# A change to a kernel

A Trainium2 kernel in raw Bass. Each change is traced through the code before it is run; then its result is given, and at the end why.

## The inputs

From the reference program:

~~~python
kernel_name = 'mk_early_fusion_embed_d2_tok_img1024_r4_2883b9'
~~~

The reference program's inputs, by name, type and shape:

~~~text
x: float32 [32, 96, 96, 3]
x_txt: int32 [32, 32]
L0_tok_W_proj: float32 [256, 768]
L0_tok_b_proj: float32 [256]
L0_tok_pos_emb: float32 [36, 256]
L0_txt_weights: float32 [1026, 256]
L0_attn_ln_gamma: float32 [256]
L0_attn_ln_beta: float32 [256]
L0_attn_Wq: float32 [32, 32]
L0_attn_bq: float32 [32]
L0_attn_Wk: float32 [32, 32]
L0_attn_bk: float32 [32]
L0_attn_Wv: float32 [32, 32]
L0_attn_bv: float32 [32]
L0_attn_Wp: float32 [32, 32]
L0_attn_u_bias: float32 [8, 32]
L0_attn_v_bias: float32 [8, 32]
L0_attn_Wo: float32 [256, 256]
L0_attn_bo: float32 [256]
L0_ffn_w1: float32 [1024, 256]
L0_ffn_conv_w: float32 [1024, 1, 3]
L0_ffn_conv_b: float32 [1024]
L0_ffn_w2: float32 [256, 1024]
L1_attn_qkv_w: float32 [48, 256]
L1_attn_qkv_b: float32 [48]
L1_attn_proj_w: float32 [256, 256]
L1_attn_proj_b: float32 [256]
L1_ffn_Wr: float32 [8, 256]
L1_ffn_br: float32 [8]
L1_ffn_W1: float32 [8, 1024, 256]
L1_ffn_b1: float32 [8, 1024]
L1_ffn_W2: float32 [8, 256, 1024]
L1_ffn_b2: float32 [8, 256]
~~~

## The kernel

This version passes the check below. Parts that the changes do not touch are left out, as marked.

~~~python
import numpy as np
import concourse.bass as bass
from concourse import mybir
from contextlib import ExitStack
F32 = mybir.dt.float32
BF16 = mybir.dt.bfloat16
I32 = mybir.dt.int32
U32 = mybir.dt.uint32
ALU = mybir.AluOpType
ACT = mybir.ActivationFunctionType
AX = mybir.AxisListType
RED = bass.bass_isa.ReduceOp
P = 128
B, S_IMG, S_TXT = 32, 36, 32
S = S_IMG + S_TXT
NTOK = B * S
D = 256
C = D // P
TILES = NTOK // P
# ... lines 20 to 41 left out
E = 8
MAX_TILES = (NTOK + E * (P - 1)) // P
DOWN_AFTER = 4
EPS = 1e-5
MAGIC = 1.5 * 2.0 ** 23
# ... lines 47 to 65 left out
def program(nc, a, out):
    ctx = ExitStack()
    with ctx:
        def sb(name, shape, dt=F32):
            return ctx.enter_context(nc.sbuf_tensor(name, shape, dt))
# ... lines 71 to 73 left out
        hT_t = sb("hT", [P, C * NTOK])
        yT_t = sb("yT", [P, C * NTOK])
# ... lines 76 to 130 left out
        r = Region(yT_t, 0, C * NTOK)
        tok_i = r.take([NTXT], I32, TAB)
# ... lines 133 to 152 left out
        qstep = sb("qstep", [P, TILES])
        qinv = sb("qinv", [P, TILES])
        r = Region(tm_t, 0, TILES * D)
        kbd = [r.take([C, HC * S]) for _ in range(DEEP)]
        qu = [r.take([C, S]) for _ in range(DEEP)]
        yst = [r.take([C, S]) for _ in range(DEEP)]
        qv = r.take([C, S])
        ctxn = r.take([H, DH], parts=S)
        ctxT = r.take([C, S])
        r = last_experts()
        pbd = r.take([C, HC * SP1])
        posp = [r.take([C, HC * SP1], parts=S) for _ in range(2)]
        poss = [r.take([C, HC * S], parts=S) for _ in range(2)]
        sx = [r.take([H, S], parts=S) for _ in range(2)]
        pr = [r.take([H, S], parts=S) for _ in range(2)]
        prT = r.take([H, S], parts=S)
        vaug = [r.take([H, DH + 1], parts=S) for _ in range(2)]
        rz = r.take([H], parts=S)
        mx = [r.take([H], parts=S) for _ in range(2)]
        r = Region(moe_w, DIAG_SLOT * WE, (DIAG_SLOT + 1) * WE)
        pe_bd = r.take([C, HC * SP1])
        wp_bd = r.take([P])
        r = last_experts()
        sv = [r.take([FJ, GN]) for _ in range(2)]
        si = r.take([FJ, GN], BF16)
        uu = [r.take([GB, S + 2]) for _ in range(len(UP_BANKS))]
        tt = {j: r.take([GB, S]) for j in range(FJ) if j not in PE_CHUNKS}
        am = [r.take([GN]) for _ in range(2)]
        r = Region(moe_w, DIAG_SLOT * WE, (DIAG_SLOT + 1) * WE)
        diag = r.take([len(PE_CHUNKS), 3, P])
        mr = [r.take([GN]) for _ in range(2)]
        mi = [r.take([GN]) for _ in range(2)]
        fo = [r.take([C, GN]) for _ in range(2)]
        ziT = yT_t[:, 0:NTOK].bitcast(BF16).rearrange("p (c n) -> p c n", c=C)
        rsb = yT_t[:, NTOK:2 * NTOK]
        wqkv = sb("wqkv", [P, C * 3 * HS])
        wqkv_v = wqkv[:, :].rearrange("p (c n) -> p c n", c=C)
        bq1 = sb("bq1", [HS, 1])
        bk1 = sb("bk1", [HS, 1])
        bv1 = sb("bv1", [S, HS])
        pj = sb("pj", [HS, D])
        pjb = sb("pjb", [P, C])
        cmask = sb("cmask", [S, S])
        pj_raw = carve_pj = Region(moe_w, RAW_SLOT * WE, (RAW_SLOT + 1) * WE).take([D, NREP], parts=HS)
        r = Region(tm_t, 0, TILES * D)
        y7 = [r.take([C, GN]) for _ in range(2)]
        q7 = [r.take([GN], parts=HS) for _ in range(2)]
        k7 = [r.take([GN], parts=HS) for _ in range(2)]
        v7 = [r.take([GB, HS], parts=S) for _ in range(2)]
        w7 = [r.take([GB, S], parts=S) for _ in range(2)]
        o7 = [r.take([GN], parts=HS) for _ in range(2)]
        wr = sb("wr", [P, C * E])
        br = sb("br", [P, E])
        lg = sb("lg", [P, TILES * E])
        lgv = lg[:, :].rearrange("p (t e) -> p t e", e=E)
        z3 = hT_t[:, :].rearrange("p (t d) -> p t d", t=TILES)
        r = Region(yT_t, 0, C * NTOK)
        zTs = [r.take([C, 2 * P]) for _ in range(2)]
        oh = r.take([TILES, E])
        ohb = r.take([TILES, E], BF16)
        rt = r.take([TILES, E])
        rcol = r.take([TILES])
        rev = r.take([E])
        thr = r.take([E, TILES])
        cmp_ = r.take([E, TILES])
        cntp = r.take([E])
        cntb = r.take([E], BF16)
        nt = r.take([E])
        tend = r.take([E])
        tst = r.take([E])
        it24 = r.take([MAX_TILES, E])
        te = r.take([MAX_TILES])
        triu = r.take([P], BF16)
# ... lines 226 to 231 stand in the diff
        r = Region(yT_t, 0, C * NTOK)
        xt = [r.take([D]) for _ in range(2)]
        xT = [r.take([D]) for _ in range(2)]
        h1 = r.take([FF])
        hTm = r.take([FJ, P])
        ysb = [r.take([D]) for _ in range(2)]
        b1s = [r.take([FJ]) for _ in range(2)]
        GATH = 6
        fg = z3
        ps = ctx.enter_context(nc.psum_tensor("ps", [P, 8, PSUM_W], F32))
        scr = [nc.dram_tensor(f"shift{i}", [H, S * SP1], F32, kind="Internal").ap() for i in range(2)]
        xs = nc.dram_tensor("sorted_rows", [MAX_TILES * P, D], F32, kind="Internal").ap()
        ys = nc.dram_tensor("sorted_out", [MAX_TILES * P, D], F32, kind="Internal").ap()
        (pool_past, sync_past, ld_emb, ld_txt, ld_ln, ld_at, ld_w12, ld_ff, ld_a1, ld_pj, ld_rt, ld_b2, ld_pe, ld_moe, ld_moe5, ld_moe467,
         consts, iotas, txt_step, posb_ok, emb_mm, emb_out, txt_mm, txt_out,
         ln_staged, ln_tokps, ln_tok, ln_bn, ln_ba, ln_mv, ln_ve, ln_rstd, ln_z, ln_zT, ln_out,
         q_z, q_amax, q_step, q_inv, q_mul, q_diag, q_bps,
         wq_abs, wq_sum, wq_mean, wq_inv, wq_a, wq_b, wq_done, pj_done) = [sem(n) for n in (
             "pool_past sync_past ld_emb ld_txt ld_ln ld_at ld_w12 ld_ff ld_a1 ld_pj ld_rt ld_b2 ld_pe ld_moe ld_moe5 ld_moe467 "
             "consts iotas txt_step posb_ok emb_mm emb_out txt_mm txt_out "
             "ln_staged ln_tokps ln_tok ln_bn ln_ba ln_mv ln_ve ln_rstd ln_z ln_zT ln_out "
             "q_z q_amax q_step q_inv q_mul q_diag q_bps "
             "wq_abs wq_sum wq_mean wq_inv wq_a wq_b wq_done pj_done").split()]
        (at_bias, at_pbps, at_pbd, at_y, at_qkps, at_qkv, at_vps, at_v, at_posps, at_posp, at_cps, at_s, at_mx,
         at_sub, at_p, at_pTps, at_pT, at_ctxps, at_rz, at_ctx, at_ctxTps, at_ctxT, at_wops, at_res, at_ones) = [
             sem(n) for n in (
                 "at_bias at_pbps at_pbd at_y at_qkps at_qkv at_vps at_v at_posps at_posp at_cps at_s at_mx "
                 "at_sub at_p at_pTps at_pT at_ctxps at_rz at_ctx at_ctxTps at_ctxT at_wops at_res at_ones").split()]
        (ff_pad, ff_diag, ff_cv, ff_mm, ff_u, ff_t1, ff_t2, ff_t3, ff_s, ff_am, ff_red, ff_mr, ff_mi, ff_mul, ff_si, ff_ops,
         ff_fo, ff_fo_free, ff_res) = [sem(n) for n in (
             "ff_pad ff_diag ff_cv ff_mm ff_u ff_t1 ff_t2 ff_t3 ff_s ff_am ff_red ff_mr ff_mi ff_mul ff_si ff_ops "
             "ff_fo ff_fo_free ff_res").split()]
        (a1_y, a1_qps, a1_kps, a1_q, a1_k, a1_vps, a1_v, a1_wps, a1_w, a1_ops, a1_o, a1_pps, a1_res) = [
            sem(n) for n in (
                "a1_y a1_qps a1_kps a1_q a1_k a1_vps a1_v a1_wps a1_w a1_ops a1_o a1_pps a1_res").split()]
        (z_kept, rt_c, rt_lgps, rt_lg, rt_step, rt_cntps, rt_pos, rt_te, rt_pps, rt_cb, sc_zero, sc_rows,
         mo_b1, mo_xTps, mo_xT, mo_h1ps, mo_h1a, mo_h1b, mo_hTps, mo_hTa, mo_hTb, mo_yps, mo_y,
         fin_add, fin_out, st_zero) = [
            sem(n) for n in (
                "z_kept rt_c rt_lgps rt_lg rt_step rt_cntps rt_pos rt_te rt_pps rt_cb sc_zero sc_rows "
                "mo_b1 mo_xTps mo_xT mo_h1ps mo_h1a mo_h1b mo_hTps mo_hTa mo_hTb mo_yps mo_y "
                "fin_add fin_out st_zero").split()]
        ld_patch = [sem(f"ld_patch{i}") for i in range(EG)]
        at_out = [sem(f"at_out{i}") for i in range(2)]
        at_in = [sem(f"at_in{i}") for i in range(2)]
        mo_xin = [sem(f"mo_xin{i}") for i in range(2)]
        mo_yout = [sem(f"mo_yout{i}") for i in range(2)]
        fin_in = [sem(f"fin_in{i}") for i in range(GATH)]
        block = ctx.enter_context(nc.Block())
        def tokps(par):
            return ps[:, par, :]
        def zTps(par):
            return ps[:, 2 + par, :]
        def pairs_then_last(e, step, last):
            step(0, 0, 2)
            step(1, 1, 2)
            with e.Fori(1, PAIRS // 2) as i:
                step(2 * i, 0, 2)
                step(2 * i + 1, 1, 2)
            last(PAIRS, 0, 1)
        def on_pe(g, j):
            return g * len(PE_CHUNKS) + sum(c <= j for c in PE_CHUNKS)
        def on_dve(g, j):
            return g * (FJ - len(PE_CHUNKS)) + sum(c <= j for c in range(FJ) if c not in PE_CHUNKS)
        def batches(e, part, order):
            def step(i, q):
                for name, lag in order:
                    b, turn = DEEP * i + q - lag, (DEEP // 2) * i + (q - lag) // 2
                    if not isinstance(b, int) or 0 <= b < B:
                        part[name](b, (q - lag) % DEEP, turn)
            for s in range(2 * DEEP):
                step(s // DEEP, s % DEEP)
            with e.Fori(2, B // DEEP) as i:
                for q in range(DEEP):
                    step(i, q)
            for s in range(B, B + LAG):
                step(s // DEEP, s % DEEP)
        @block.sync
        def _(sp):
            sp.dma_start(wproj, a["w_proj"]).then_inc(ld_emb, 16)
            for g in range(EG):
                sp.dma_start(patches[:, g], a["patches"][:, g]).then_inc(ld_patch[g], 16)
                if g == 0:
                    sp.dma_start(posb, a["pos"]).then_inc(ld_emb, 16)
                    sp.dma_start(bproj[:, :], a["b_proj"]).then_inc(ld_emb, 16)
            sp.dma_start(w1raw, a["w1"]).then_inc(ld_w12, 16)
            sp.dma_start(w2raw, a["w2"]).then_inc(ld_w12, 16)
            for t, n in ((gamma, "gamma"), (beta, "beta")):
                sp.dma_start(t[:, :], a[n]).then_inc(ld_ln, 16)
            for t, n in ((bqu, "u_bias"), (bqv, "v_bias"), (wsum[:, 0:1], "bq"), (bk0, "bk"), (bv0, "bv"),
                         (bo0, "bo"), (wq_bd, "wq"), (wk_bd, "wk"), (wv_bd, "wv"), (wo, "wo")):
                sp.dma_start(t[:, :], a[n]).then_inc(ld_at, 16)
            for t, n in ((convw, "conv_w"), (convb, "conv_b")):
                sp.dma_start(t[:, :], a[n]).then_inc(ld_ff, 16)
            for t, n in ((wqkv, "wqkv"), (bq1, "bq1"), (bk1, "bk1"), (bv1, "bv1"), (pjb, "pjb")):
                sp.dma_start(t[:, :], a[n]).then_inc(ld_a1, 16)
            for t, n in ((wr, "wr"), (br, "br"), (b1, "b1")):
                sp.dma_start(t[:, :], a[n]).then_inc(ld_rt, 16)
            for e in range(W_EARLY):
                sp.dma_start(moe_w[:, e * WE:(e + 1) * WE], a["moe_w"][:, e]).then_inc(ld_moe, 16)
            def scores_back(b, q, turn):
                par = q % 2
                wait(sp, at_s, b - 1)
                sp.sem_inc(sync_past, 1)
                sp.wait_ge(at_out[par], 16 * turn + 16)
                sp.dma_start(poss[par].rearrange("p a (h c) -> p (a h) c", c=S),
                             scr[par][:, S:S + S * S].rearrange("h (i c) -> i h c", c=S)).then_inc(at_in[par], 16)
            def scores_out(b, q, turn):
                par = q % 2
                wait(sp, at_in[par], 16 * turn)
                sp.sem_inc(sync_past, 1)
                sp.wait_ge(at_posp, b + 1)
                sp.dma_start(scr[par].rearrange("h (i c) -> i h c", c=SP1),
                             posp[par].rearrange("p a (h c) -> p (a h) c", c=SP1)).then_inc(at_out[par], 16)
            batches(sp, {"back": scores_back, "out": scores_out}, [("back", 2), ("out", 1)])
# ... lines 347 to 355 stand in the diff
            sp.wait_ge(ff_res, GROUPS)
            for e in (DIAG_SLOT, *range(RAW_SLOT + 1, E)):
                sp.dma_start(moe_w[:, e * WE:(e + 1) * WE], a["moe_w"][:, e]).then_inc(ld_moe467, 16)
            sp.dma_start(b2[:, :], a["b2"]).then_inc(ld_b2, 16)
            def rows_in(i, par):
                wait(sp, mo_xTps, i - 1)
                sp.dma_start(xt[par], xs[bass.ds(i * P, P), :]).then_inc(mo_xin[par], 16)
            def rows_out(i, par):
                sp.wait_ge(mo_y, i + 1)
                sp.dma_start(ys[bass.ds(i * P, P), :], ysb[par]).then_inc(mo_yout[par], 16)
            sp.wait_ge(sc_rows, 16 * TILES)
            rows_in(0, 0)
            rows_in(1, 1)
            with sp.Fori(0, MAX_TILES // 2 - 1) as i:
                for par in range(2):
                    rows_in(2 * i + 2 + par, par)
                    rows_out(2 * i + par, par)
            rows_out(MAX_TILES - 2, 0)
            rows_out(MAX_TILES - 1, 1)
            for t in range(TILES):
                sp.wait_ge(fin_add, t + 1)
                sp.dma_start(out[t * P:(t + 1) * P, :], tm[:, t]).then_inc(fin_out, 16)
            sp.wait_ge(fin_out, 16 * TILES)
        @block.gpsimd
        def _(gp):
            gp.iota(gidx, [[1, NTXT]], base=0, channel_multiplier=0,
                    allow_small_or_imprecise_dtypes=True).then_inc(iotas, 1)
            gp.iota(base.rearrange("p (b s) -> p b s", b=B), [[S_TXT, B], [0, S_TXT]], base=0,
                    channel_multiplier=0, allow_small_or_imprecise_dtypes=True).then_inc(iotas, 1)
            gp.iota(pid[:, :], [[0, 1]], base=0, channel_multiplier=1,
                    allow_small_or_imprecise_dtypes=True).then_inc(iotas, 1)
            gp.memset(ident[:, :], 0.0).then_inc(consts, 1)
            gp.memset(onesf[:, :], 1.0).then_inc(consts, 1)
            gp.memset(neg_half[:, :], -0.5).then_inc(consts, 1)
            gp.memset(hmask[:, :], 1.0).then_inc(consts, 1)
            gp.memset(cmask[:, :], 1.0).then_inc(consts, 1)
            gp.wait_ge(consts, 5)
            gp.affine_select(out=ident[:, :], in_=ident[:, :], compare_op=ALU.not_equal, fill=1.0,
                             base=0, pattern=[[-1, P]], channel_multiplier=1).then_inc(consts, 1)
            gp.affine_select(out=cmask[:, :], in_=cmask[:, :], compare_op=ALU.is_ge, fill=0.0,
                             base=0, pattern=[[1, S]], channel_multiplier=-1).then_inc(consts, 1)
            gp.affine_select(out=hmask[:, :], in_=hmask[:, :], compare_op=ALU.is_ge, fill=0.0,
                             base=0, pattern=[[-DH, HC]], channel_multiplier=1).then_inc(consts, 1)
            gp.wait_ge(consts, 8)
            gp.affine_select(out=hmask[:, :], in_=hmask[:, :], compare_op=ALU.is_ge, fill=0.0,
                             base=DH - 1, pattern=[[DH, HC]], channel_multiplier=-1).then_inc(consts, 1)
            gp.tensor_copy(identb[:, :], ident[:, :]).then_inc(consts, 1)
            def past(gp):
                gp.sem_inc(pool_past, 1)
            def ln_rstd_all(k):
                for part, (lo, hi) in enumerate(PARTS):
                    n = 2 * k + part + 1
                    gp.wait_ge(ln_mv, n)
                    if k == 0:
                        gp.tensor_scalar(ve[:, lo:hi], var[:, lo:hi], 1.0 + EPS, EPS * EPS,
                                         ALU.mult, ALU.add).then_inc(ln_ve, 1)
                    else:
                        gp.tensor_scalar(ve[:, lo:hi], var[:, lo:hi], EPS, None, ALU.add).then_inc(ln_ve, 1)
                    gp.wait_ge(ln_ve, n)
                    gp.tensor_tensor(rstd[:, lo:hi], ve[:, lo:hi], neg_half[:, lo:hi], ALU.pow).then_inc(ln_rstd, 1)
            ln_rstd_all(0)
            for par in range(2):
                gp.memset(vaug[par][:, :, DH:DH + 1], 1.0).then_inc(at_ones, 1)
            def y_slice(b, q, turn):
                wait(gp, at_vps, b - 3)
                gp.tensor_copy(yst[q], yT[:, :, bass.ds(b * S, S)]).then_inc(at_y, 1)
            def weight_sums(b, q, turn):
                if isinstance(b, int) and b == 2:
                    for n in range(2):
                        gp.wait_ge(wq_abs, n + 1)
                        gp.partition_all_reduce(wsum[:, 2 + n:3 + n], w1m[:, n:n + 1], P,
                                                RED.add).then_inc(wq_sum, 1)
            def subtract_max(b, q, turn):
                gp.wait_ge(at_mx, b + 1)
                gp.tensor_tensor(sx[q % 2], sx[q % 2], mx[q % 2].unsqueeze(2).to_broadcast([S, H, S]),
                                 ALU.subtract).then_inc(at_sub, 1)
            gp.wait_ge(ln_out, LN_STEPS)
            batches(gp, {"y": y_slice, "sub": subtract_max, "weights": weight_sums},
                    [("y", 0), ("sub", 3), ("weights", 0)])
            gp.wait_ge(wq_done, 2)
            gp.memset(zeros, 0.0).then_inc(st_zero, 1)
            gp.wait_ge(ld_ff, 32)
            gp.wait_ge(at_pbd, 2)
            for n, j in enumerate(PE_CHUNKS):
                for k in range(3):
                    ins = gp.tensor_scalar(diag[:, n, k], ident[:, :], convw[:, 3 * j + k:3 * j + k + 1], None,
                                           ALU.mult)
            ins.then_inc(ff_diag, 1)
            ln_rstd_all(1)
            def step_diagonal(u, par, n):
                wait(gp, q_bps, u - 1)
                past(gp)
                for m in range(n):
                    ins = gp.tensor_tensor(stage[par][:, m * P:(m + 1) * P], ident[:, :],
                                           qstep[:, bass.ds(2 * u + m, 1)].to_broadcast([P, P]), ALU.mult)
                ins.then_inc(q_diag, 1)
            gp.wait_ge(q_step, 1)
            gp.wait_ge(ln_tokps, 2 * LN_STEPS)
            pairs_then_last(gp, step_diagonal, step_diagonal)
            for u in uu:
                gp.memset(u[:, :, 0:1], 0.0)
                gp.memset(u[:, :, S + 1:S + 2], 0.0).then_inc(ff_pad, 1)
            def quantise(g, par):
                gp.wait_ge(ff_am, g + 1)
                wait(gp, ff_fo, g - 1)
                past(gp)
                gp.partition_all_reduce(mr[par], am[par], P, RED.absmax).then_inc(ff_red, 1)
                gp.wait_ge(ff_red, g + 1)
                past(gp)
                gp.tensor_scalar(mr[par], mr[par], EPS, 1.0 / 127.0, ALU.max, ALU.mult).then_inc(ff_mr, 1)
                if isinstance(g, int) and g == GROUPS - 1:
                    return
                gp.wait_ge(ff_mi, g + 1)
                gp.tensor_tensor(sv[par], sv[par], mi[par].unsqueeze(1).to_broadcast([P, FJ, GN]),
                                 ALU.mult).then_inc(ff_mul, 1)
            def ff_add(g, par):
                gp.wait_ge(ff_fo, g + 1)
                gp.tensor_tensor(hT[:, :, bass.ds(g * GN, GN)], hT[:, :, bass.ds(g * GN, GN)], fo[par],
                                 ALU.add).then_inc(ff_res, 1)
                gp.wait_ge(ff_res, g + 1)
                gp.sem_inc(ff_fo_free, 1)
            gp.sem_inc(ff_fo_free, 2)
            quantise(0, 0)
            def two_groups(i):
                quantise(2 * i + 1, 1)
                ff_add(2 * i, 0)
                quantise(2 * i + 2, 0)
                ff_add(2 * i + 1, 1)
            two_groups(0)
            with gp.Fori(1, GROUPS // 2 - 1) as i:
                two_groups(i)
            quantise(GROUPS - 1, 1)
            ff_add(GROUPS - 2, 0)
            ff_add(GROUPS - 1, 1)
            ln_rstd_all(2)
            ln_rstd_all(3)
            gp.wait_ge(rt_lg, LN_STEPS)
            gp.iota(rev, [[-1, E]], base=E, channel_multiplier=0,
                    allow_small_or_imprecise_dtypes=True).then_inc(rt_c, 1)
            gp.iota(thr, [[0, E], [P, TILES]], base=0, channel_multiplier=0,
                    allow_small_or_imprecise_dtypes=True).then_inc(rt_c, 1)
            gp.iota(it24, [[1, MAX_TILES], [0, E]], base=0, channel_multiplier=0,
                    allow_small_or_imprecise_dtypes=True).then_inc(rt_c, 1)
            gp.memset(onesb, 1.0).then_inc(rt_c, 1)
            gp.wait_ge(rt_c, 4)
            gp.affine_select(out=triu, in_=onesb, compare_op=ALU.is_gt, fill=0.0, base=0,
# ... lines 502 to 508 stand in the diff
            def bias_slice(i, par):
                e = gp.value_load(tei[0:1, bass.ds(i, 1)], min_val=0, max_val=E - 1)
                wait(gp, mo_hTa, i - 1)
                wait(gp, mo_hTb, i - 1)
                past(gp)
                gp.tensor_copy(b1s[par], b1[:, bass.ds(e * FJ, FJ)]).then_inc(mo_b1, 1)
            gp.wait_ge(rt_te, 1)
            bias_slice(0, 0)
            bias_slice(1, 1)
            with gp.Fori(1, MAX_TILES // 2) as i:
# ... lines 519 to 526 stand in the diff
                                      bass.IndirectOffsetOnAxis(ap=posu[:, t:t + 1], axis=0)
                                      ).then_inc(fin_in[t % GATH], 16)
        @block.scalar
        def _(act):
            act.dma_start(tok_i, a["x_txt"]).then_inc(ld_txt, 16)
            act.dma_start(tab, a["table"]).then_inc(ld_emb, 16)
            act.dma_start(wp_bd, a["wp"]).then_inc(ld_pe, 16)
            act.dma_start(pe_bd, a["pe_bd"]).then_inc(ld_pe, 16)
            for m in range(4):
                c, half = m // 2, m % 2
                act.wait_ge(txt_mm, m + 1)
                dst = hT[:, c].rearrange("p (b s) -> p b s", s=S)[:, half * B // 2:(half + 1) * B // 2, S_IMG:S]
                act.activation(dst, ps[:, 4 + m, 0:PSUM_W].rearrange("p (b s) -> p b s", s=S_TXT),
                               ACT.Copy).then_inc(txt_out, 1)
            for c in range(C):
                act.wait_ge(at_pbps, c + 1)
                act.activation(pbd[:, c], ps[:, 4 + c, 0:HC * SP1], ACT.Copy).then_inc(at_pbd, 1)
            def evac_tok(k):
                def step(u, par, n):
                    g = k * LN_STEPS + u
                    act.wait_ge(ln_tokps, g + 1)
                    act.activation(tm_t[:, bass.ds(u * 2 * D, n * D)], tokps(par)[:, 0:n * D],
                                   ACT.Copy).then_inc(ln_tok, 1)
                pairs_then_last(act, step, step)
            def evac_zT(k):
                def step(u, par, n):
                    g = k * LN_STEPS + u
                    act.wait_ge(ln_zT, g + 1)
                    w = n * P
                    if k == 0:
                        for c in range(C):
                            ins = act.activation(yT[:, c, bass.ds(u * 2 * P, w)], zTps(par)[:, c * w:(c + 1) * w],
                                                 ACT.Identity, bias=beta[:, c:c + 1], scale=gamma[:, c:c + 1])
                    elif k == 1:
                        src = zTps(par).bitcast(BF16)[:, 0:C * w].rearrange("p (c n) -> p c n", c=C)
                        act.activation(ziT[:, :, bass.ds(u * 2 * P, w)], src, ACT.Copy)
                        act.wait_ge(q_bps, u + 1)
                        ins = act.activation(rsb[:, bass.ds(u * 2 * P, w)], ps[:, 4 + par, 0:w], ACT.Copy,
                                             scale=w1m[:, 0:1])
                    elif k == 2:
                        src = zTps(par)[:, 0:C * w].rearrange("p (c n) -> p c n", c=C)
                        ins = act.activation(yT[:, :, bass.ds(u * 2 * P, w)], src, ACT.Copy)
                    else:
                        wait(act, rt_lgps, u - 1)
                        src = zTps(par)[:, 0:C * w].rearrange("p (c n) -> p c n", c=C)
                        ins = act.activation(zTs[par][:, :, 0:w], src, ACT.Copy)
                    ins.then_inc(ln_out, 1)
                    if k == 3:
                        act.activation(hT_t[:, bass.ds(u * 2 * D, n * D)], z[par][:, 0:n * D],
                                       ACT.Copy).then_inc(z_kept, 1)
                pairs_then_last(act, step, step)
            act.wait_ge(ld_ln, 32)
            act.wait_ge(emb_out, EG * C)
            evac_tok(0)
            evac_zT(0)
            def exps(b, q, turn):
                act.wait_ge(at_sub, b + 1)
                wait(act, at_pTps, b - 1)
                act.activation(pr[q % 2], sx[q % 2], ACT.Exp, scale=1.0 / D ** 0.5).then_inc(at_p, 1)
            def evac_v(b, q, turn):
                act.wait_ge(at_vps, b + 1)
                wait(act, at_ctxps, b - 1)
                act.activation(vaug[q % 2][:, :, 0:DH], ps[0:S, 1, 0:D].rearrange("p (h d) -> p h d", h=H),
                               ACT.Copy).then_inc(at_v, 1)
            def evac_ctxT(b, q, turn):
                act.wait_ge(at_ctxTps, b + 1)
                wait(act, at_wops, b)
                act.activation(ctxT, ps[:, 0, 0:C * S].rearrange("p (c n) -> p c n", c=C), ACT.Identity,
                               bias=bv0[:, 0:1]).then_inc(at_ctxT, 1)
            def evac_pT(b, q, turn):
                act.wait_ge(at_pTps, b + 1)
                wait(act, at_ctxps, b)
                act.activation(prT.rearrange("p (a h) c -> p a (h c)", a=C), ps[0:S, 6:8, 0:HC * S],
                               ACT.Copy).then_inc(at_pT, 1)
# ... lines 601 to 687 left out
            with act.Fori(1, MAX_TILES // 2 - 1) as i:
                expert_step(2 * i, 0)
                expert_step(2 * i + 1, 1)
            expert_step(MAX_TILES - 2, 0)
            expert_step(MAX_TILES - 1, 1, more=False)
        @block.vector
        def _(dve):
# ... lines 695 to 704 left out
            step(dve.scalar_tensor_tensor(sepv, tokf, 4.0, gidx, ALU.is_equal, ALU.mult))
# ... lines 706 to 708 left out
            step(dve.scalar_tensor_tensor(padv, tokf, 1.0, padv, ALU.is_equal, ALU.mult))
# ... lines 710 to 716 left out
            step(dve.scalar_tensor_tensor(runs, runs, 1.0, runp, ALU.add, ALU.mult))
# ... lines 718 to 733 left out
            def ternary_part(b, q, turn):
# ... lines 735 to 743 left out
                elif b == 2:
                    dve.wait_ge(wq_sum, 2)
                    dve.tensor_scalar(w1m[:, :], wsum[:, 2:4], 1.0 / (D * FF), EPS, ALU.mult,
# ... lines 747 to 749 left out
                elif b == 3:
                    dve.wait_ge(wq_inv, 1)
                    for n, raw in enumerate((w1raw, w2raw)):
                        dve.tensor_scalar(raw, raw, wsum[:, n:n + 1], MAGIC, ALU.mult, ALU.add).then_inc(wq_a, 1)
                elif b in (4, 5):
                    dve.wait_ge(wq_a, n + 1)
                    dve.tensor_scalar(raw, raw, -MAGIC, -1.0, ALU.add, ALU.max).then_inc(wq_b, 1)
# ... lines 757 to 771 left out
            def moments(k, part):
# ... lines 773 to 780 left out
                dve.scalar_tensor_tensor(m[:, 3], m[:, 1], 0.25, m[:, 1], ALU.mult, ALU.mult)
                dve.tensor_scalar(mean[:, lo:hi], m[:, 2], 0.5, None, ALU.mult).then_inc(ln_ba, 1)
                dve.wait_ge(ln_ba, n + 2)
                dve.scalar_tensor_tensor(var[:, lo:hi], m[:, 0], 1.0 / D, m[:, 3], ALU.mult,
# ... lines 785 to 801 left out
            def normalise(k):
                def step(u, par, n):
# ... lines 804 to 807 left out
                    for m in range(n):
                        t = 2 * u + m
                        dst = z[par][:, m * D:(m + 1) * D]
                        ins = dve.tensor_scalar(dst, tm_t[:, bass.ds(t * D, D)], mean[:, bass.ds(t, 1)],
                                                rstd[:, bass.ds(t, 1)], ALU.subtract, ALU.mult)
# ... lines 813 to 830 left out
            def norm_ctx(b, q, turn):
# ... lines 832 to 836 left out
                dve.tensor_tensor(ctxn, c_ps[:, :, 0:DH], rz.unsqueeze(2).to_broadcast([S, H, DH]),
                                  ALU.mult).then_inc(at_ctx, 1)
            def evac_qk(b, q, turn):
# ... lines 840 to 845 left out
                for c in range(C):
                    k_ps = ps[:, 0, (C + c) * S:(C + c + 1) * S]
                    ins = dve.scalar_tensor_tensor(
                        kbd[q][:, c].rearrange("p (h n) -> p h n", h=HC),
                        k_ps.unsqueeze(1).to_broadcast([P, HC, S]), bk0[:, 0:1],
                        hmask[:, :].unsqueeze(2).to_broadcast([P, HC, S]), ALU.add, ALU.mult)
# ... lines 852 to 875 left out
            def z_tiles(i, n):
                for m in range(n):
                    t = 4 * i + m
                    x = tm_t[:, bass.ds(t * D, D)]
                    dve.tensor_scalar(x, x, mean[:, bass.ds(t, 1)], rstd[:, bass.ds(t, 1)],
                                      ALU.subtract, ALU.mult).then_inc(q_z, 1)
# ... lines 882 to 889 left out
            dve.tensor_scalar(qstep[:, :], amax[:, :], EPS, 1.0 / 127.0, ALU.max, ALU.mult).then_inc(q_step, 1)
# ... lines 891 to 893 left out
            def quant_step(u, par, n):
                g = LN_STEPS + u
                for m in range(n):
                    t = 2 * u + m
                    x = tm_t[:, bass.ds(t * D, D)]
                    ins = dve.tensor_scalar(x, x, qinv[:, bass.ds(t, 1)], MAGIC, ALU.mult, ALU.add)
# ... lines 900 to 902 left out
                dve.tensor_scalar(zb[par][:, 0:n * D], tm_t[:, bass.ds(u * 2 * D, n * D)], -MAGIC, None,
# ... lines 904 to 906 left out
            def dequant(g, j):
# ... lines 908 to 913 left out
                dve.tensor_tensor(uu[j % 4][:, :, 1:S + 1], ps[:, UP_BANKS[j % 4], 0:GN].rearrange("p (b s) -> p b s", b=GB),
                                  rsb[:, bass.ds(g * GN, GN)].rearrange("p (b s) -> p b s", b=GB),
                                  ALU.mult).then_inc(ff_u, 1)
            def taps(g, j):
                n = on_dve(g, j)
                dve.wait_ge(ff_t1, n)
                dve.scalar_tensor_tensor(tt[j], uu[j % 4][:, :, 0:S], convw[:, 3 * j:3 * j + 1], tt[j],
                                         ALU.mult, ALU.add).then_inc(ff_t2, 1)
                dve.wait_ge(ff_t2, n)
                dve.scalar_tensor_tensor(tt[j], uu[j % 4][:, :, 2:S + 2], convw[:, 3 * j + 2:3 * j + 3], tt[j],
                                         ALU.mult, ALU.add).then_inc(ff_t3, 1)
# ... lines 925 to 931 left out
            def round_si(g, gpar):
                dve.wait_ge(ff_mul, g + 1)
                wait(dve, ff_ops, g)
                dve.tensor_scalar(si, sv[gpar], MAGIC, -MAGIC, ALU.add, ALU.add).then_inc(ff_si, 1)
            def ff_out(g, gpar):
                dve.wait_ge(ff_ops, g + 1)
                wait(dve, ff_fo_free, g + 1)
                for c in range(C):
                    ins = dve.scalar_tensor_tensor(fo[gpar][:, c], ps[:, 4 + c, 0:GN], w1m[:, 1:2], mr[gpar],
                                                   ALU.mult, ALU.mult)
# ... lines 942 to 980 left out
            dve.tensor_tensor(sv[1], sv[1], mi[1].unsqueeze(1).to_broadcast([P, FJ, GN]),
                              ALU.mult).then_inc(ff_mul, 1)
# ... lines 983 to 1000 left out
            def y_group(g, par):
                dve.tensor_copy(y7[par], yT[:, :, bass.ds(g * GN, GN)]).then_inc(a1_y, 1)
            def evac_v7(g, par):
                dve.wait_ge(a1_vps, g + 1)
                wait(dve, a1_ops, g - 1)
                dve.tensor_tensor(v7[par], ps[0:S, 2, 0:GB * HS].rearrange("p (b d) -> p b d", b=GB),
                                  bv1[:, :].unsqueeze(1).to_broadcast([S, GB, HS]), ALU.add).then_inc(a1_v, 1)
            def mask7(g, par):
                dve.wait_ge(a1_wps, g + 1)
                dve.tensor_tensor(w7[par], ps[0:S, 3, 0:GN].rearrange("p (b n) -> p b n", b=GB),
                                  cmask[:, :].unsqueeze(1).to_broadcast([S, GB, S]), ALU.mult).then_inc(a1_w, 1)
            def add7(g, par):
                dve.wait_ge(a1_pps, g + 1)
                for c in range(C):
                    dst = hT[:, c, bass.ds(g * GN, GN)]
                    ins = dve.scalar_tensor_tensor(dst, ps[:, 5 + c, 0:GN], pjb[:, c:c + 1], dst,
                                                   ALU.add, ALU.add)
                ins.then_inc(a1_res, 1)
            def step7(s, par, more=True):
                mask7(s - 1, 1 - par)
                evac_v7(s, par)
                if more:
                    y_group(s + 1, 1 - par)
                add7(s - 1, 1 - par)
            dve.wait_ge(ln_out, 3 * LN_STEPS)
            y_group(0, 0)
            y_group(1, 1)
            dve.wait_ge(ld_a1, 80)
            evac_v7(0, 0)
            step7(1, 1)
            with dve.Fori(1, GROUPS // 2 - 1) as i:
                for par in range(2):
                    step7(2 * i + par, par)
            step7(GROUPS - 2, 0)
            step7(GROUPS - 1, 1, more=False)
            mask7(GROUPS - 1, 1)
            add7(GROUPS - 1, 1)
            dve.wait_ge(a1_res, GROUPS)
            gather_stats(3)
            dve.wait_ge(ln_staged, 4 * LN_STEPS)
            normalise(3)
            dve.wait_ge(ld_rt, 48)
            dve.wait_ge(rt_lgps, LN_STEPS)
            dve.tensor_tensor(lgv, ps[:, 4, 0:TILES * E].rearrange("p (t e) -> p t e", e=E),
                              br[:, :].unsqueeze(1).to_broadcast([P, TILES, E]), ALU.add).then_inc(rt_lg, LN_STEPS)
            n[0] = 0
            def rstep(ins):
                n[0] += 1
                ins.then_inc(rt_step, 1)
                dve.wait_ge(rt_step, n[0])
            dve.wait_ge(rt_c, 5)
            dve.wait_ge(rt_lg, LN_STEPS)
            rstep(dve.tensor_reduce(rcol, lgv, AX.X, ALU.max))
            rstep(dve.tensor_tensor(rt, lgv, rcol.unsqueeze(2).to_broadcast([P, TILES, E]), ALU.is_equal))
            rstep(dve.tensor_tensor(rt, rt, rev.unsqueeze(1).to_broadcast([P, TILES, E]), ALU.mult))
            rstep(dve.tensor_reduce(rcol, rt, AX.X, ALU.max))
            rstep(dve.tensor_tensor(oh, rev.unsqueeze(1).to_broadcast([P, TILES, E]),
                                    rcol.unsqueeze(2).to_broadcast([P, TILES, E]), ALU.is_equal))
            dve.tensor_copy(ohb, oh)
            rstep(dve.tensor_reduce(cntp, oh.rearrange("p t e -> p e t"), AX.X, ALU.add))
            dve.tensor_copy(cntb, cntp).then_inc(rt_cb, 1)
            dve.wait_ge(rt_cntps, 1)
            rstep(dve.tensor_copy(nt, ps[:, 5, 0:E]))
            rstep(dve.tensor_tensor(cmp_, nt.unsqueeze(2).to_broadcast([P, E, TILES]), thr, ALU.is_gt))
            rstep(dve.tensor_reduce(nt, cmp_, AX.X, ALU.add))
            rstep(dve.tensor_tensor_scan(tend, onesf[:, 0:E], nt, 0.0, ALU.mult, ALU.add))
            rstep(dve.tensor_tensor(tst, tend, nt, ALU.subtract))
            rstep(dve.tensor_scalar(tst, tst, float(P), None, ALU.mult))
            dve.wait_ge(rt_pps, 1)
            rstep(dve.tensor_tensor(rt, ps[:, 6, 0:TILES * E].rearrange("p (t e) -> p t e", e=E),
                                    tst.unsqueeze(1).to_broadcast([P, TILES, E]), ALU.add))
            rstep(dve.tensor_tensor(rt, rt, oh, ALU.mult))
            rstep(dve.tensor_reduce(rcol, rt, AX.X, ALU.add))
# ... lines 1074 to 1079 stand in the diff
                wait(dve, mo_hTps, i)
                dve.tensor_copy(h1[:, PSUM_W:FF], ps[:, 1, :]).then_inc(mo_h1b, 1)
            def relu_b(i, par):
                dve.wait_ge(mo_hTps, i + 1)
                dve.wait_ge(mo_b1, i + 1)
                for j in range(FJ // 2, FJ):
                    ins = dve.tensor_scalar(hTm[:, j], ps[:, 3, (j - FJ // 2) * P:(j - FJ // 2 + 1) * P],
                                            b1s[par][:, j:j + 1], 0.0, ALU.add, ALU.max)
                ins.then_inc(mo_hTb, 1)
            def out_y(i, ii, par):
                e = dve.value_load(tei[0:1, bass.ds(i, 1)], min_val=0, max_val=E - 1)
                dve.wait_ge(mo_yps, i + 1)
                wait(dve, mo_yout[par], 16 * ii)
                dve.tensor_tensor(ysb[par], ps[:, 4 + par, 0:D], b2[:, bass.ds(e * D, D)],
                                  ALU.add).then_inc(mo_y, 1)
            dve.wait_ge(rt_te, 1)
            dve.wait_ge(ld_b2, 16)
            evac_h(0, 0)
            relu_b(0, 0)
            evac_h(1, 1)
            out_y(0, 0, 0)
            relu_b(1, 1)
            def two_tiles(i):
                for par in range(2):
                    s = 2 * i + par
                    evac_h(s, par)
                    out_y(s - 1, i + par - 1, 1 - par)
                    relu_b(s, par)
            two_tiles(1)
            with dve.Fori(2, MAX_TILES // 2) as i:
                two_tiles(i)
            out_y(MAX_TILES - 1, MAX_TILES // 2 - 1, 1)
            for t in range(TILES):
                dve.wait_ge(fin_in[t % GATH], 16 * (t // GATH + 1))
                dve.tensor_tensor(tm[:, t], tm[:, t], fg[:, t], ALU.add).then_inc(fin_add, 1)
        @block.tensor
        def _(pe):
            pe.wait_ge(ld_emb, 64)
            for g in range(EG):
                pe.wait_ge(ld_patch[g], 16)
                for c in range(C):
                    m = g * C + c
                    wait(pe, emb_out, m - 3)
                    for k in range(KP):
                        ins = pe.matmul(ps[:, m % 4, 0:EGN], wproj[:, k, c * P:(c + 1) * P],
                                        patches[:, g, k], start=(k == 0), stop=(k == KP - 1))
                    ins.then_inc(emb_mm, 1)
            pe.wait_ge(txt_step, 11)
            for m in range(4):
                c, half = m // 2, m % 2
                pe.matmul(ps[:, 4 + m, 0:PSUM_W], tab[:, c * P:(c + 1) * P],
                          sepv[:, half * PSUM_W:(half + 1) * PSUM_W], start=True, stop=True).then_inc(txt_mm, 1)
            pe.wait_ge(ld_pe, 32)
            pe.wait_ge(txt_out, 4)
            for c in range(C):
                pe.matmul(ps[:, 4 + c, 0:HC * SP1], wp_bd, pe_bd[:, c], start=True, stop=True).then_inc(at_pbps, 1)
            def to_tokens(k):
                def step(u, par, n):
                    g = k * LN_STEPS + u
                    pe.wait_ge(ln_staged, g + 1)
                    wait(pe, ln_tok, g - 1)
                    for m in range(n):
                        for c in range(C):
                            ins = pe.transpose(tokps(par)[:, m * D + c * P:m * D + (c + 1) * P],
                                               stage[par][:, c * n * P + m * P:c * n * P + (m + 1) * P],
                                               ident[:, :])
                    ins.then_inc(ln_tokps, 1)
                if k != 2:
                    pairs_then_last(pe, step, step)
                else:
                    for u in range(DOWN_AFTER):
                        step(u, u % 2, 2)
                    down(GROUPS - 1)
# ... lines 1153 to 1395 left out
            def up_e(i, par):
                e = pe.value_load(tei[0:1, bass.ds(i, 1)], min_val=0, max_val=E - 1)
# ... lines 1398 to 1415 left out
            def down_e(i, par):
                e = pe.value_load(tei[0:1, bass.ds(i, 1)], min_val=0, max_val=E - 1)
# ... lines 1418 to 1445 left out
            with pe.Fori(2, MAX_TILES // 2 - 1) as i:
                two_tiles(i)
            s = MAX_TILES - 2
            up_e(s, 0)
            down_e(s - 1, 1)
            rows_T(s + 1, MAX_TILES // 2 - 1, 1)
# ... lines 1452 to 1456 left out
def lay_out(i):
# ... lines 1458 to 1461 left out
    def heads(w):
        m = np.zeros((P, P), w.dtype)
# ... lines 1464 to 1470 left out
    pe = np.zeros((S, D), np.float32)
    pe[:, 0::2] = np.sin(pos * div)
    pe[:, 1::2] = np.cos(pos * div)
    pe_bd = np.zeros((P, C, HC, SP1), np.float32)
# ... lines 1475 to 1517 left out
def kernel(**inputs):
# ... lines 1519 to 1527 left out
    out = nc.dram_tensor("out_rows", (NTOK, D), F32, kind="ExternalOutput").ap()
# ... lines 1529 to 1531 left out
~~~

## The check

Each version is built for the chip and then run in the instruction-level simulator with its race detector on. The run must end, and the outputs must be finite and agree with the reference within bounds. A version can fail by a data race, a semaphore race, a deadlock, NaN or inf, wrong values, a read of memory that it has not written, or a refusal by the build. The simulator fills memory that was never written with NaN and refuses most reads of bytes that still belong to an earlier tile. The race detector takes semaphore waits and drains, with what follows from them, as order. Queue order serves between TensorE's matmuls and transposes, except in the row-tile case below; on another engine it does not order a compute instruction's write after an earlier compute instruction's read, whatever the distance. It also counts as data races, when nothing orders them, two engines on one PSUM bank and 32-partition quadrant, reads included; two matmuls from different row tiles of one tiling mode into one bank and quadrant; and two Pool instructions in which different Q7 cores both read or both write the same 16 partitions, the cores being counted from each operand's start partition. A wait on an engine's compute instruction covers its earlier compute instructions. Most reads of SBUF or PSUM bytes last written under another tensor's name are refused, padding included.

## Change 1, to the kernel above

~~~diff
--- before.py
+++ after.py
@@ -226,6 +226,7 @@
         onesb = r.take([P], BF16)
         posu = sb("posu", [P, TILES], U32)
         tei = sb("tei", [1, MAX_TILES], I32)
+        used = sb("used", [1, 2], I32)
         zeros = Region(moe_w, RAW_SLOT * WE, (RAW_SLOT + 1) * WE).take([MAX_TILES // 3 * D])
         b2 = wi
         b1 = sb("b1", [P, E * FJ])
@@ -347,9 +348,10 @@
             sp.wait_ge(st_zero, 1)
             for n in range(3):
                 k = MAX_TILES // 3 * P
-                sp.dma_start(xs[n * k:(n + 1) * k, :].rearrange("(p t) d -> p (t d)", p=P),
-                             zeros).then_inc(sc_zero, 16)
-            sp.wait_ge(sc_zero, 48)
+                for rows in (xs, ys):
+                    sp.dma_start(rows[n * k:(n + 1) * k, :].rearrange("(p t) d -> p (t d)", p=P),
+                                 zeros).then_inc(sc_zero, 16)
+            sp.wait_ge(sc_zero, 96)
             sp.dma_start(pj_raw, a["pj"]).then_inc(ld_pj, 16)
             sp.wait_ge(pj_done, 1)
             sp.dma_start(moe_w[:, RAW_SLOT * WE:(RAW_SLOT + 1) * WE], a["moe_w"][:, RAW_SLOT]).then_inc(ld_moe5, 16)
@@ -502,7 +504,7 @@
                              pattern=[[1, P]], channel_multiplier=-1).then_inc(rt_c, 1)
             gp.wait_ge(rt_pos, 1)
             gp.wait_ge(z_kept, LN_STEPS)
-            gp.wait_ge(sc_zero, 48)
+            gp.wait_ge(sc_zero, 96)
             for t in range(TILES):
                 gp.indirect_dma_start(xs, bass.IndirectOffsetOnAxis(ap=posu[:, t:t + 1], axis=0),
                                       z3[:, t], None).then_inc(sc_rows, 16)
@@ -519,8 +521,11 @@
                 bias_slice(2 * i, 0)
                 bias_slice(2 * i + 1, 1)
             gp.wait_ge(sc_rows, 16 * TILES)
-            gp.wait_ge(mo_yout[0], 16 * MAX_TILES // 2)
-            gp.wait_ge(mo_yout[1], 16 * MAX_TILES // 2)
+            counts = [gp.value_load(used[0:1, par:par + 1], min_val=8 * (NTOK // P), max_val=8 * MAX_TILES)
+                      for par in range(2)]
+            for par in range(2):
+                gp.wait_ge(mo_yout[par], counts[par])
+            past(gp)
             for t in range(TILES):
                 wait(gp, fin_add, t - GATH + 1)
                 gp.indirect_dma_start(fg[:, t], None, ys,
@@ -1074,6 +1079,11 @@
             dve.tensor_copy(posu[:, :], rcol).then_inc(rt_pos, 1)
             rstep(dve.tensor_tensor(it24, it24, tend.unsqueeze(1).to_broadcast([P, MAX_TILES, E]), ALU.is_ge))
             rstep(dve.tensor_reduce(te, it24, AX.X, ALU.add))
+            for par in range(2):
+                rstep(dve.tensor_scalar(cntp[0:1, par:par + 1], tend[0:1, E - 1:E], 0.5, (0.25, -0.25)[par],
+                                        ALU.mult, ALU.add))
+            rstep(dve.tensor_scalar(cntp[0:1, 0:2], cntp[0:1, 0:2], MAGIC, -MAGIC, ALU.add, ALU.add))
+            dve.tensor_scalar(used[:, :], cntp[0:1, 0:2], 16.0, None, ALU.mult)
             dve.tensor_scalar(tei[:, :], te[0:1, :], float(E - 1), None, ALU.min).then_inc(rt_te, 1)
             def evac_h(i, par):
                 dve.wait_ge(mo_h1ps, i + 1)
~~~

### Trace

1. The diff, hunk by hunk.
- Hunk 1: new SBUF tensor `used`, [1, 2], I32.
- Hunk 2 (sync): the zero fill also covers DRAM `ys`; six DMAs on `sc_zero`, wait 48 becomes 96.
- Hunk 3 (gpsimd): the `sc_zero` wait before the scatter becomes 96.
- Hunk 4 (gpsimd): the two fixed `mo_yout` waits are replaced by waits on values loaded from `used`; `past(gp)` is added.
- Hunk 5 (vector): three `rstep` instructions on `cntp[0:1, 0:2]`, the first two reading `tend`, then a write of `used`.

2. Numbers. NTOK = 32 × 68 = 2176, TILES = 17, MAX_TILES = (2176 + 8 × 127) // 128 = 24. k = 8 × 128 = 1024 rows; three fills cover 3072 rows, all of `ys`. `zeros` is 8 × 256 floats per partition, the same shape for both targets. `used` adds 8 bytes.

3. Hunks 2 and 3. Can `sc_zero` be misread? Six DMAs × 16 = 96, and both waits ask for the total. `sp.wait_ge(sc_zero, 96)` stands before the `pj_raw` load, which overwrites the RAW_SLOT region holding `zeros`, and before every `rows_out`. The fill of `ys` has therefore landed before any result tile is written there.

4. Hunk 5, values. `tend[0, 7]` is n, the count of used tiles, at least 17 and at most 24. For n = 20: 10.25 and 9.75 both round to 10, giving 160 and 160. For n = 21: 10.75 rounds to 11 and 10.25 to 10, giving 176 and 160. For n = 24: 192 and 192, the old constants (16 × 24 // 2). These are ceil(n/2) even tiles and floor(n/2) odd tiles.

5. Are the bounds kept? min_val = 8 × 17 = 136, max_val = 192. For n = 17 the odd count is 8 × 16 = 128, below 136. n = 17 needs every expert's count to be a multiple of 128, which eight data-dependent counts are very unlikely to give. n = 18 gives 144, inside the range.

6. Hunk 5, order. Is `cntp` free? Its last reader is `dve.tensor_copy(cntb, cntp).then_inc(rt_cb, 1)`, followed by `rstep` waits on later Vector instructions, and such a wait covers earlier ones. The PSUM counts are read from `ps[:, 5, 0:E]`, not from `cntp`. `tend` was written under an `rstep`. The three new `rstep`s chain write to read. The write of `used` has no increment, but the next instruction carries `then_inc(rt_te, 1)`, and `gp.wait_ge(rt_te, 1)` precedes the `value_load`. Both elements are written under the name `used`. `tei` reads `te`, closed by its own `rstep`. The float to I32 form equals that of the `tei` line, on SBUF, from partition 0. Any TensorE waits on `rt_step` would be in lines left out; the new increments come after all old ones, so lower thresholds keep their meaning.

7. Hunk 4, the increments. `rows_out(i, par)` waits `mo_y` ≥ i + 1, then writes tile i of `ys` with `then_inc(mo_yout[par], 16)`. It still runs for all 24 tiles, so each semaphore climbs to 192. The new waits generally sit below that total.

8. Can a partial wait be met by the wrong DMA? The Trainium skill, "DMA: Bandwidth & Descriptors", states that two DMAs in flight on one semaphore can fill each other's count. `out_y(i, ii, par)` holds `wait(dve, mo_yout[par], 16 * ii)` before it increments `mo_y`. Tile 2 waits `mo_yout[0]` ≥ 16, tile 3 waits `mo_yout[1]` ≥ 16 (two_tiles(2): `out_y(3, 1, 1)`), tile 20 waits ≥ 160, tile 23 waits ≥ 176. The sync queue issues tile i only after `mo_y` ≥ i + 1, so each DMA on a parity is issued after the previous one reached its full 16. With n = 20, 160 on `mo_yout[0]` means exactly tiles 0, 2, …, 18. The value is unambiguous about which data landed.

9. Is the following increment ordered with the Pool wait? With n = 20, tile 20's DMA raises `mo_yout[0]` from 160 to 176. It is ordered after Vector's wait at 160, not after Pool's wait at 160. The count only rises, so the wait passes either way, and the increments that first meet it are fixed by step 8. The printed code has the same shape in `sp.wait_ge(fin_add, t + 1)`, where Vector may run ahead, though with compute increments. The Trainium skill does not say how the detector treats this for DMA counts; by the argument of step 8 no different increments can meet the wait.

10. The gather against the trailing writes. The read is `gp.indirect_dma_start(fg[:, t], None, ys, ...)`, with the whole of `ys` as source and indices from `posu`. Indices are `tst` plus a rank within the expert, so all lie below n × 128. When is the gather issued? Pool first finishes the bias loop: `bias_slice(23, 1)` waits `mo_hTa` and `mo_hTb` ≥ 22, so `relu_b(21)` is done, and `out_y(20)` stands before it on Vector. This says nothing of the DMAs for tiles 20 to 23. Tiles 22 and 23 are computed after that point. For any n ≤ 23 the gather runs while `rows_out` writes tiles n…23 of `ys`, with no wait between them.

11. Do those accesses share bytes? The rows fetched lie in tiles 0…n−1, covered by step 8; the rows written lie in tiles n…23. By bytes touched they are disjoint. The declared source operand, however, spans all 3072 rows, written rows included. Whether the detector counts the fetched rows or the declared operand is not given by a printed line, and the Trainium skill does not say. On the bytes, there is no conflict; the zero fill also leaves every row of `ys` written under its name before any read.

12. The gather's destination. `fg = z3` is `hT_t`, whose scatter reads are closed by `gp.wait_ge(sc_rows, 16 * TILES)`, unchanged. The removed waits also ordered the final phase after the whole expert loop. The final adds sit on Vector after `out_y(23)` and touch `tm` and `fg`; the `out` DMAs follow `rows_out(23, 1)` on sync and wait `fin_add`. The expert buffers do not live in `hT_t`.

13. Deadlock and kernel end. Both counts are at most 192 and are reached. Gathers 0…5 need no `fin_add`; gather 6 waits for add 0, which waits for `fin_in[0]` and stands on Vector behind `out_y(23)`. `past(gp)` raises `pool_past`, on which no printed line waits. The writes of tiles 22 and 23 are now covered by no `mo_yout` wait when n ≤ 22. A register as wait value already appears inside the `Fori` loops.

14. Weighing. No fault is certain from the printed lines. The riskiest new access is the gather from `ys` beside the trailing `rows_out` writes; it is closed by `gp.wait_ge(mo_yout[par], counts[par])` for the rows actually fetched. If the declared operand is counted, a data race on `ys` comes first; a semaphore objection at the partial wait ranks second. The forecast is a pass, with moderate confidence.

Verdict before the run: it passes the check (chance of passing: 62 in 100).

### Result

The version passed the check.

## Why change 1 passed

A near version failed with a semaphore race:

~~~text
SemaphoreRace: Pool (I-826) waits for semaphore $243 mo_yout0 >= 168, which can be met part-way through SP (I-258) (incremented it to 176): on hardware the wait may pass before all of it has landed.
~~~

From that version to this one:

~~~diff
--- before.py
+++ after.py
@@ -349,7 +349,8 @@
             for n in range(3):
                 k = MAX_TILES // 3 * P
-                sp.dma_start(xs[n * k:(n + 1) * k, :].rearrange("(p t) d -> p (t d)", p=P),
-                             zeros).then_inc(sc_zero, 16)
-            sp.wait_ge(sc_zero, 48)
+                for rows in (xs, ys):
+                    sp.dma_start(rows[n * k:(n + 1) * k, :].rearrange("(p t) d -> p (t d)", p=P),
+                                 zeros).then_inc(sc_zero, 16)
+            sp.wait_ge(sc_zero, 96)
             sp.dma_start(pj_raw, a["pj"]).then_inc(ld_pj, 16)
             sp.wait_ge(pj_done, 1)
@@ -504,5 +505,5 @@
             gp.wait_ge(rt_pos, 1)
             gp.wait_ge(z_kept, LN_STEPS)
-            gp.wait_ge(sc_zero, 48)
+            gp.wait_ge(sc_zero, 96)
             for t in range(TILES):
                 gp.indirect_dma_start(xs, bass.IndirectOffsetOnAxis(ap=posu[:, t:t + 1], axis=0),
@@ -1080,7 +1081,8 @@
             rstep(dve.tensor_reduce(te, it24, AX.X, ALU.add))
             for par in range(2):
-                rstep(dve.tensor_scalar(cntp[0:1, par:par + 1], tend[0:1, E - 1:E], 8.0, 8.0 * (1 - par), ALU.mult,
-                                        ALU.add))
-            dve.tensor_scalar(used[:, :], cntp[0:1, 0:2], 8.0 * MAX_TILES, None, ALU.min)
+                rstep(dve.tensor_scalar(cntp[0:1, par:par + 1], tend[0:1, E - 1:E], 0.5, (0.25, -0.25)[par],
+                                        ALU.mult, ALU.add))
+            rstep(dve.tensor_scalar(cntp[0:1, 0:2], cntp[0:1, 0:2], MAGIC, -MAGIC, ALU.add, ALU.add))
+            dve.tensor_scalar(used[:, :], cntp[0:1, 0:2], 16.0, None, ALU.mult)
             dve.tensor_scalar(tei[:, :], te[0:1, :], float(E - 1), None, ALU.min).then_inc(rt_te, 1)
             def evac_h(i, par):
~~~

The place most likely to break is `gp.wait_ge(mo_yout[par], counts[par])`, which can now stop below the final 192. Each `rows_out` DMA adds 16 to `mo_yout[par]`. The Trainium skill, "DMA: Bandwidth & Descriptors", states that only the full 16 means all data landed, so the loaded count must be a multiple of 16.

The near version computed 8n + 8 for the even tiles and 8n for the odd tiles. For every n below 24 one of the two is 8 short of a multiple of 16. The message shows `mo_yout0 >= 168`: 8n + 8 = 168 gives n = 20, and 168 lies between 160 and 176, inside SP (I-258), by count the eleventh even write, tile 20. Message and skill page agree.

This version forms n/2 + 0.25 and n/2 − 0.25, rounds with `MAGIC, -MAGIC`, then multiplies by `16.0`. For n = 20 both counts are 160, which is tiles 0 to 19. The code also keeps one DMA in flight per semaphore: `wait(dve, mo_yout[par], 16 * ii)` precedes the `mo_y` increment that releases the next write. The fixed waits at 192 protected the earlier kernel.

The pass is a simulator result; the chip is not run.

The trace in hindsight. The "no wait between them" of step 10 is too broad: gathers 6 to 16 wait for `fin_add`, whose adds follow `out_y(22)` and `out_y(23)` on Vector, and the `mo_yout` waits there at 176 cover the writes of tiles 20 and 21. Steps 4 and 8 decided it: counts of 160/160, 176/160 and 192/192 recompute, each a multiple of 16 with one DMA in flight per parity. The run settles, for these inputs only, the doubts of steps 9 and 11: no objection to the wait at a whole multiple below the total, nor to the gather from `ys` beside the trailing `rows_out` writes. The near message implies n = 20; n = 17, whose odd count 128 is below min_val 136, is not run. Step 6 rested on left-out TensorE lines, steps 8 and 10 on the left-out helper `wait`.

To carry over. When a fixed wait on a DMA semaphore is replaced by a count computed on the chip, evaluate the count for odd and even cases and check that each is a multiple of 16. Check also that each increment the count leaves out is ordered after the wait or after the increments that the wait counts; a line that keeps only one DMA in flight on that semaphore is enough.
